# A change to a kernel

A Trainium2 kernel in raw Bass. Each change is traced through the code before it is run; then its result is given, and at the end why.

## The inputs

From the reference program:

~~~python
kernel_name = 'mk_audio_tower_d4_tok_audfeat256_r4_b3e719'
~~~

The reference program's inputs, by name, type and shape:

~~~text
x: float32 [16, 250, 64]
L0_tok_W_qry: float32 [64, 64]
L0_tok_W_key: float32 [64, 64]
L0_tok_v: float32 [64]
L0_tok_b: float32 [64]
L0_attn_Wq: float32 [64, 64]
L0_attn_bq: float32 [64]
L0_attn_Wk: float32 [64, 64]
L0_attn_bk: float32 [64]
L0_attn_Wv: float32 [64, 64]
L0_attn_bv: float32 [64]
L0_ffn_attention_mask: float32 [8, 1, 1, 1024]
L0_ffn_wr: float32 [64, 1]
L0_ffn_br: float32 [1]
L0_ffn_w1: float32 [64, 256]
L0_ffn_b1: float32 [256]
L0_ffn_w2: float32 [256, 64]
L0_ffn_b2: float32 [64]
L1_attn_Wqkv: float32 [192, 64]
L1_attn_bqkv: float32 [192]
L1_attn_Wproj: float32 [64, 64]
L1_attn_bproj: float32 [64]
L1_attn_temperature: float32 [1, 8, 1, 1]
L1_ffn_Wr: float32 [64, 64]
L1_ffn_br: float32 [64]
L1_ffn_W1: float32 [64, 64, 128]
L1_ffn_b1: float32 [64, 128]
L1_ffn_W2: float32 [64, 128, 64]
L1_ffn_b2: float32 [64, 64]
L2_attn_W_Q: float32 [64, 64]
L2_attn_W_K: float32 [64, 64]
L2_attn_W_V: float32 [64, 64]
L2_ffn_Wr: float32 [64, 8]
L2_ffn_br: float32 [8]
L2_ffn_W1: float32 [8, 64, 64]
L2_ffn_b1: float32 [8, 64]
L2_ffn_g1: float32 [8, 64]
L2_ffn_be1: float32 [8, 64]
L2_ffn_m1: float32 [8, 64]
L2_ffn_v1: float32 [8, 64]
L2_ffn_W2: float32 [8, 64, 64]
L2_ffn_b2: float32 [8, 64]
L2_ffn_g2: float32 [8, 64]
L2_ffn_be2: float32 [8, 64]
L2_ffn_m2: float32 [8, 64]
L2_ffn_v2: float32 [8, 64]
L2_ffn_Wo: float32 [8, 64, 64]
L2_ffn_bo: float32 [8, 64]
L3_attn_ln_gamma: float32 [64]
L3_attn_ln_beta: float32 [64]
L3_attn_Wq: float32 [64, 64]
L3_attn_bq: float32 [64]
L3_attn_Wk: float32 [64, 64]
L3_attn_bk: float32 [64]
L3_attn_Wv: float32 [64, 64]
L3_attn_bv: float32 [64]
L3_attn_Wpos: float32 [64, 64]
L3_attn_bpos: float32 [64]
L3_attn_Wo: float32 [64, 64]
L3_attn_bo: float32 [64]
L3_attn_u_bias: float32 [1, 4, 1, 16]
L3_attn_v_bias: float32 [1, 4, 1, 16]
L3_ffn_W1: float32 [64, 256]
L3_ffn_b1: float32 [256]
L3_ffn_Wg: float32 [256, 8]
L3_ffn_bg: float32 [8]
L3_ffn_Wd: float32 [8, 256, 64]
L3_ffn_bd: float32 [8, 64]
~~~

## The kernel

This version passes the check below. Parts that the changes do not touch are left out, as marked.

~~~python
from contextlib import ExitStack
import numpy as np
import concourse.bass as bass
from concourse import mybir
F32 = mybir.dt.float32
I32 = mybir.dt.int32
U32 = mybir.dt.uint32
BF16 = mybir.dt.bfloat16
ALU = mybir.AluOpType
ACT = mybir.ActivationFunctionType
AX = mybir.AxisListType
SEQS, FRAMES, FEAT, WINDOW = 16, 250, 64, 9
POS = FRAMES - WINDOW + 1
PAIRS = SEQS // 2
COLS = PAIRS * POS
TILE = POS // 2
TILES = 2 * PAIRS
CHUNK = 4 * TILE
# ... lines 19 to 24 left out
def tile(j):
    return slice(j * TILE, (j + 1) * TILE)
# ... lines 27 to 81 left out
def layer_norm(nc, name, h, x, w, ps):
    with Stage(nc, name) as s:
# ... lines 84 to 90 left out
        with nc.Block() as block:
# ... lines 92 to 115 left out
            def _(dve):
# ... lines 117 to 120 left out
                dve.reciprocal(rstd[:], std[:]).then_inc(rstd_ready, 1)
# ... lines 122 to 125 left out
def window_attention(nc, x_dram, h, w, ps):
    with Stage(nc, "win") as s:
        frames = s.sb("frames", [128, PAIRS, FRAMES])
        query = s.sb("query", [128, PAIRS, POS])
        key = s.sb("key", [128, PAIRS, FRAMES])
        hidden = s.sb("hidden", [128, WINDOW, PAIRS, POS])
        scores = s.sb("scores", [2 * WINDOW, COLS])
        token = s.sb("token", [TILE, TILES * 2, WINDOW])
        top = s.sb("top", [TILE, TILES * 2])
        total = s.sb("total", [TILE, TILES * 2])
# ... lines 136 to 140 left out
        turned, top_ready, less_top, exp_ready = s.sem("turned"), s.sem("top_ready"), s.sem("less_top"), s.sem("exp_ready")
        total_ready, inverse_ready, weight_ready = s.sem("total_ready"), s.sem("inverse_ready"), s.sem("weight_ready")
        rows_turned, rows_kept = s.sem("rows_turned"), s.sem("rows_kept")
        spread_ready, product_ready, added = s.sem("spread_ready"), s.sem("product_ready"), s.sem("added")
        with nc.Block() as block:
# ... lines 146 to 149 left out
            def _(pe):
# ... lines 151 to 166 left out
                for j in range(TILES):
                    pe.wait_ge(scores_kept, j // 4 + 1)
                    mm = pe.transpose(ps[4][0:TILE, 18 * j:18 * j + 18], scores[:, tile(j)], w["ident"][0:18, 0:18])
                mm.then_inc(turned, 1)
                pe.wait_ge(weight_ready, 1)
                for j in range(TILES):
                    mm = pe.transpose(ps[j // 4][0:18, tile(j % 4)], token[:, 2 * j:2 * j + 2, :], w["ident"][0:TILE, 0:TILE])
# ... lines 174 to 185 left out
            def _(act):
# ... lines 187 to 193 left out
                for c in range(CHUNKS):
                    act.wait_ge(scores_ready, c + 1)
                    act.activation(scores[:, chunk(c)], ps[c][0:18, :CHUNK], ACT.Copy).then_inc(scores_kept, 1)
                act.wait_ge(less_top, 1)
                act.activation(token[:], token[:], ACT.Exp).then_inc(exp_ready, 1)
                for c in range(CHUNKS):
                    act.wait_ge(rows_turned, c + 1)
                    act.activation(weight_rows[:, chunk(c)], ps[c][0:18, :CHUNK], ACT.Copy).then_inc(rows_kept, 1)
            @block.vector
            def _(dve):
                for c in range(CHUNKS):
                    dve.wait_ge(key_ready, c + 1)
                    dve.tensor_copy(key[:, 2 * c:2 * c + 2, :], ps[4 + c][:, :2 * FRAMES].rearrange("p (b n) -> p b n", b=2)).then_inc(key_kept, 1)
                dve.wait_ge(key_kept, CHUNKS)
                dve.wait_ge(query_kept, CHUNKS)
                for o in range(WINDOW):
                    dve.tensor_tensor(hidden[:, o], query[:], key[:, :, o:o + POS], ALU.add).then_inc(sum_ready, 1)
# ... lines 211 to 215 left out
                dve.wait_ge(exp_ready, 1)
                dve.tensor_reduce(total[:], token[:], AX.X, ALU.add).then_inc(total_ready, 1)
                dve.wait_ge(total_ready, 1)
                dve.reciprocal(top[:], total[:]).then_inc(inverse_ready, 1)
                dve.wait_ge(inverse_ready, 1)
# ... lines 221 to 239 left out
def batch_axis_attention(nc, h, x, w, ps):
    blocks, hd = 8, 8
    with Stage(nc, "mix") as s:
        pos_major = {n: s.sb(n + "_pos", [TILE, 2, blocks, SEQS, hd]) for n in ("query", "key", "value")}
        entry_major = {n: s.sb(n + "_entry", [128, COLS]) for n in ("query", "key", "value")}
        row_major = {n: s.sb(n + "_row", [TILE, TILES, 128]) for n in ("key", "value")}
        mixed = s.sb("mixed", [TILE, 2, SEQS, blocks, hd])
        top = s.sb("top", [TILE, 2 * blocks])
        total = s.sb("total", [TILE, 2 * blocks])
        inverse = s.sb("inverse", [TILE, 2 * blocks])
# ... lines 250 to 264 left out
        mixed_ready, mixed_kept, back_ready, h_ready = (s.sem(n) for n in ("mixed_ready", "mixed_kept", "back_ready", "h_ready"))
# ... lines 266 to 268 left out
        with nc.Block() as block:
            @block.tensor
            def _(pe):
# ... lines 272 to 275 left out
                def turn(name, first, ready):
                    for b in range(4):
                        for k in range(4):
                            src = pos_major[name][:, b // 2, 4 * (b % 2) + k].rearrange("p r j -> p (r j)")
                            mm = pe.transpose(ps[first + b][:, tile(k)], src, w["ident"][0:TILE, 0:TILE])
                        mm.then_inc(ready, 1)
                def turn_rows(name, first, ready):
                    for b in range(4):
                        for k in range(4):
                            mm = pe.transpose(ps[first + b][0:TILE, 128 * k:128 * k + 128], entry_major[name][:, tile(4 * b + k)], w["ident"])
                        mm.then_inc(ready, 1)
                pe.wait_ge(qkv_kept, 3 * TILES)
                turn("key", 0, key_entry_ready)
# ... lines 289 to 292 left out
                turn_rows("key", 0, key_row_ready)
# ... lines 294 to 296 left out
                for n in range(2):
                    pe.wait_ge(key_row_kept, 4)
                    for k in range(4):
                        for t in range(2):
                            i = 2 * (4 * n + k) + t
                            mm = pe.matmul(ps[n][:, 128 * k:128 * k + 128], row_major["key"][:, i], row_major["value"][:, i],
# ... lines 303 to 313 left out
                pe.wait_ge(mixed_kept, 4)
                pe.wait_ge(context_kept, 2)
                for j in range(TILES):
                    src = mixed[:, j % 2, 2 * (j // 2):2 * (j // 2) + 2].rearrange("p r h j -> p (r h j)")
                    mm = pe.transpose(ps[j // 4][:, tile(j % 4)], src, w["ident"][0:TILE, 0:TILE])
# ... lines 319 to 321 left out
            def _(act):
                for b in range(4):
                    act.wait_ge(key_entry_ready, b + 1)
                    act.activation(entries("key", b), ps[b][:, :CHUNK].rearrange("p (k c) -> p k c", k=4), ACT.Copy).then_inc(key_entry_kept, 1)
# ... lines 326 to 329 left out
                for g in range(blocks):
                    rows_ = entry_major["key"][:, g * POS:(g + 1) * POS]
                    act.activation(rows_, rows_, ACT.Exp, bias=key_top[:, g:g + 1], accum_out=key_total[:, g:g + 1]).then_inc(key_exp, 1)
                for b in range(4):
                    act.wait_ge(key_row_ready, b + 1)
                    act.activation(row_major["key"][:, 4 * b:4 * b + 4, :], ps[b][0:TILE, :].rearrange("p (k e) -> p k e", k=4), ACT.Copy).then_inc(key_row_kept, 1)
                for b in range(4):
                    act.wait_ge(q_entry_ready, b + 1)
                    act.activation(entries("query", b), ps[4 + b][:, :CHUNK].rearrange("p (k c) -> p k c", k=4), ACT.Copy).then_inc(q_entry_kept, 1)
                for n in range(2):
                    act.wait_ge(context_ready, n + 1)
                    act.activation(context[:, 4 * n:4 * n + 4, :], ps[n][:].rearrange("p (a n) -> p a n", a=4), ACT.Copy).then_inc(context_kept, 1)
            @block.vector
            def _(dve):
                for j in range(TILES):
                    dve.wait_ge(qkv_ready, j + 1)
                    for i, n in enumerate(("query", "key", "value")):
                        got = ps[j % 8][0:TILE, 128 * i:128 * i + 128].rearrange("p (a h j) -> p h a j", a=2, h=blocks)
                        bias = w["mix_qkvb"][0:TILE, 64 * i:64 * i + 64].rearrange("p (h j) -> p h j", h=blocks).unsqueeze(2).to_broadcast([TILE, blocks, 2, hd])
# ... lines 349 to 355 left out
                dve.tensor_reduce(key_top[:], entry_major["key"][:].rearrange("p (g n) -> p g n", n=POS), AX.X, ALU.max, negate=True).then_inc(key_top_ready, 1)
# ... lines 357 to 360 left out
                dve.tensor_reduce(total[:], wide, AX.X, ALU.add).then_inc(q_total, 1)
                dve.wait_ge(q_total, 1)
                dve.reciprocal(inverse[:], total[:]).then_inc(q_inverse, 1)
                dve.wait_ge(q_inverse, 1)
                dve.tensor_scalar(top[:], inverse[:], float(SEQS * hd) ** 0.5, None, ALU.mult).then_inc(q_inverse, 1)
                dve.wait_ge(key_exp, blocks)
                dve.reciprocal(key_inverse[:], key_total[:]).then_inc(key_inverse_ready, 1)
                dve.wait_ge(key_inverse_ready, 1)
                for g in range(blocks):
                    rows_ = entry_major["key"][:, g * POS:(g + 1) * POS]
# ... lines 371 to 376 left out
                for t in range(2):
                    for n in range(2):
                        dve.wait_ge(mixed_ready, 2 * t + n + 1)
                        dst = mixed[:, t, :, 4 * n:4 * n + 4].rearrange("p r h j -> p h r j")
                        dve.tensor_copy(dst, ps[4 + 2 * t + n][0:TILE, :].rearrange("p (h r j) -> p h r j", h=4, r=SEQS)).then_inc(mixed_kept, 1)
# ... lines 382 to 385 left out
def top_half_ffn(nc, h, x, w, ps):
    kept_tokens = max(1, int(0.5 * POS)) - 1
    with Stage(nc, "cap") as s:
# ... lines 389 to 402 left out
        with nc.Block() as block:
            @block.tensor
            def _(pe):
# ... lines 406 to 409 left out
                for b in range(8):
                    for k in range(4):
                        j = 4 * (b % 4) + k
                        mm = pe.transpose(ps[b][0:TILE, tile(k)], score[:, j, b // 4].unsqueeze(1).to_broadcast([TILE, TILE]), w["ident"][0:TILE, 0:TILE])
# ... lines 414 to 423 left out
                for c in range(CHUNKS):
                    for k in range(4):
                        mm = pe.transpose(ps[c][:, tile(k)], gate_wide[:, 4 * c + k].rearrange("p a f -> p (a f)"), w["ident"][0:TILE, 0:TILE])
# ... lines 427 to 435 left out
            def _(act):
# ... lines 437 to 440 left out
                for c in range(CHUNKS):
                    act.wait_ge(gate_spread, c + 1)
                    act.activation(gate_f[:, chunk(c)], ps[c][:, :CHUNK], ACT.Copy).then_inc(gate_kept, 1)
# ... lines 444 to 478 left out
def taylor_attention(nc, h, x, w, ps):
    heads, hd, feats, group = 8, 8, 45, 8
    eps = 1e-12
    scale = float(hd) ** 0.25
    seqs = 2 * TILES
    with Stage(nc, "tay") as s:
# ... lines 485 to 487 left out
        value = s.sb("value", [TILE, seqs, heads, hd + 1])
# ... lines 489 to 493 left out
        inverse = s.sb("inverse", [TILE, 2, 4 * heads])
        y = s.sb("y", [TILE, TILES, 2, heads, hd])
# ... lines 496 to 505 left out
        def products(eng, phi, n, done):
            flat = phi.rearrange("p a h f -> p (a h) f")
            at = 0
            for i in range(hd):
                k = hd - i
# ... lines 511 to 514 left out
        with nc.Block() as block:
            @block.tensor
            def _(pe):
# ... lines 518 to 521 left out
                pe.wait_ge(key_products, hd)
# ... lines 523 to 548 left out
                for col in range(seqs):
                    if col % group == 0:
                        pe.wait_ge(query_products, hd * (col // group + 1))
                    if col >= 4:
                        pe.wait_ge(turned_kept, col - 3)
                    for g in range(4):
                        mm = pe.transpose(ps[4 + col % 4][0:90, tile(g)],
                                          phi_q[:, (col // group) % 2, col % group, 2 * g:2 * g + 2].rearrange("p h f -> p (h f)"),
                                          w["ident"][0:TILE, 0:TILE])
# ... lines 558 to 563 left out
                for j in range(TILES):
                    mm = pe.transpose(ps[4 + j // 4][:, tile(j % 4)], y[:, j].rearrange("p a h e -> p (a h e)"), w["ident"][0:TILE, 0:TILE])
# ... lines 566 to 571 left out
            def _(act):
# ... lines 573 to 578 left out
                act.activation(value[:, :, :, 1:], vectors(2, 0, seqs), ACT.Copy, scale=1.0 / POS).then_inc(value_ready, 1)
                for col in range(seqs):
# ... lines 581 to 583 left out
                    act.activation(phi_t[:, col % 4], ps[4 + col % 4][0:90, :CHUNK].rearrange("p (g n) -> p g n", g=4), ACT.Copy).then_inc(turned_kept, 1)
                for c in range(CHUNKS):
                    act.wait_ge(back_ready, c + 1)
                    act.activation(y_f[:, chunk(c)], ps[4 + c][:, :CHUNK], ACT.Copy).then_inc(back_kept, 1)
            @block.vector
            def _(dve):
# ... lines 590 to 594 left out
                dve.tensor_reduce(norm2[:].rearrange("p i a h -> p (i a h)"), squares.rearrange("p i a (h e) -> p (i a h) e", e=hd), AX.X, ALU.add).then_inc(norm2_ready, 1)
# ... lines 596 to 598 left out
                dve.reciprocal(norm2[:], norm[:]).then_inc(norm_inverse, 1)
# ... lines 600 to 605 left out
                dve.tensor_tensor(phi_k[:, :, :, 36:44], vectors(1, 0, seqs), factor[:, 1].unsqueeze(3).to_broadcast([TILE, seqs, heads, hd]), ALU.mult).then_inc(key_unit, 1)
# ... lines 607 to 612 left out
                for p in range(PAIRS):
                    dve.wait_ge(y_ready, 4 * p + 4)
                    got = ps[p % 4][0:TILE, 0:288].rearrange("p (n e) -> p n e", e=hd + 1)
                    dve.reciprocal(inverse[:, p % 2].unsqueeze(2), got[:, :, 0:1]).then_inc(y_inverse, 1)
                    dve.wait_ge(y_inverse, p + 1)
                    dve.tensor_tensor(y[:, 2 * p:2 * p + 2].rearrange("p j a h e -> p (j a h) e"), got[:, :, 1:],
                                      inverse[:, p % 2].unsqueeze(2).to_broadcast([TILE, 4 * heads, hd]), ALU.mult).then_inc(y_kept, 1)
# ... lines 620 to 624 left out
            def _(pool):
# ... lines 626 to 632 left out
                for n in range(seqs // group):
# ... lines 634 to 636 left out
                    pool.tensor_tensor(phi_q[:, n % 2, :, :, 36:44], vectors(0, lo, group),
                                       factor[:, 0, lo:lo + group].unsqueeze(3).to_broadcast([TILE, group, heads, hd]), ALU.mult).then_inc(query_unit, 1)
                    pool.wait_ge(query_unit, n + 1)
                    products(pool, phi_q[:, n % 2], group, query_products)
def expert_routing(nc, x, w, ps, r):
    cols = 2 * TILES
    tokens = r["tokens"]
    with Stage(nc, "route") as s:
# ... lines 645 to 654 left out
        before = s.sb("before", [TILE, EXPERTS, cols], BF16)
        keep = s.sb("keep", [TILE, EXPERTS, cols], BF16)
        earlier = s.sb("earlier", [TILE, TILE], BF16)
# ... lines 658 to 683 left out
        with nc.Block() as block:
            @block.tensor
            def _(pe):
# ... lines 687 to 690 left out
                for j in range(TILES):
                    mm = pe.transpose(ps[4 + j // 4][0:TILE, 128 * (j % 4):128 * (j % 4) + 128], x[:, tile(j)], w["ident"])
# ... lines 693 to 703 left out
                pe.transpose(ps[4][0:1, 128:256], expert_col[:], w["ident"]).then_inc(expert_turned, 1)
                for half in range(2):
                    for d in range(2):
                        pe.wait_ge(hot_tiles, 4 * half + 3 + d)
                        for k in range(cols):
                            mm = pe.matmul(ps[5 + d][:, 0:128], lane_hot[:, k], (tile_high if d == 0 else tile_hot)[:, k],
                                           start=(half + k == 0), stop=(half == 1 and k == cols - 1))
# ... lines 711 to 713 left out
                for j in range(TILES):
                    mm = pe.transpose(ps[j // 4][:, tile(j % 4)], combine[:, 2 * j:2 * j + 2].rearrange("p a e -> p (a e)"), w["ident"][0:TILE, 0:TILE])
# ... lines 716 to 718 left out
            def _(act):
                act.activation(earlier[:], w["moe_tri"][0:TILE, :], ACT.Copy).then_inc(consts_ready, 1)
                act.activation(ones[:], w["moe_ones"][0:TILE, :], ACT.Copy).then_inc(consts_ready, 1)
                for b in range(4):
                    act.wait_ge(token_ready, b + 1)
                    act.activation(token_major[:, 8 * b:8 * b + 8].rearrange("p a f -> p (a f)"), ps[4 + b][0:TILE, :], ACT.Copy).then_inc(token_kept, 1)
# ... lines 725 to 727 left out
                act.activation(r["expert"][:], ps[4][0:1, 128:256], ACT.Copy).then_inc(expert_kept, 1)
                act.wait_ge(source_ready, 4)
                act.activation(low_digit[:], ps[6][:, 0:128], ACT.Copy).then_inc(low_kept, 1)
                for c in range(CHUNKS):
                    act.wait_ge(combine_turned, c + 1)
                    act.activation(r["combine_t"][:, chunk(c)], ps[c][:, :CHUNK], ACT.Copy).then_inc(combine_kept, 1)
            @block.vector
            def _(dve):
# ... lines 736 to 755 left out
                dve.reciprocal(r["gates"][:, 0], denominator[:]).then_inc(gates_ready, 1)
# ... lines 757 to 801 left out
                for half in range(2):
                    mine = slice(cols * half, cols * half + cols)
                    if half:
# ... lines 805 to 807 left out
                    dve.wait_ge(hot_tiles, 4 * half + 2)
                    dve.tensor_scalar(tile_high[:], tile_hot, w["moe_high"][0:TILE, :], None, ALU.mult).then_inc(hot_tiles, 1)
                    dve.wait_ge(hot_tiles, 4 * half + 3)
# ... lines 811 to 830 left out
def expert_tables(nc, w, ps, r, experts_in):
    ring, group = 8, 4
    with Stage(nc, "table") as s:
# ... lines 834 to 845 left out
        with nc.Block() as block:
# ... lines 847 to 854 left out
            def _(pe):
                pe.wait_ge(experts_in, 32)
                pe.wait_ge(ones_ready, 1)
                with pe.Fori(0, TABLE_TILES // ring) as i:
                    for g in range(2):
                        pe.wait_ge(gathered[g], 16 * group * i + 16 * group)
                        pe.sem_inc(rows_here, 1)
                        for k in range(group):
                            mm = pe.transpose(ps[g][0:FEAT, 128 * k:128 * k + 128], rows_in[:, group * g + k, :], w["ident"])
# ... lines 864 to 870 left out
                    for g in range(2):
                        pe.wait_ge(hidden_kept, 2 * i + g + 1)
                        for k in range(group):
                            mm = pe.transpose(ps[4 + g][:, 128 * k:128 * k + 128], hidden[:, group * g + k, :], w["ident"])
# ... lines 875 to 892 left out
            def _(act):
                with act.Fori(0, TABLE_TILES // ring) as i:
# ... lines 895 to 897 left out
                    for g in range(2):
                        act.wait_ge(out_ready, 2 * i + g + 1)
                        act.wait_ge(stored[g], 16 * i + 16)
                        act.activation(out[:, group * g:group * g + group, :], ps[6 + g][:, 0:group * FEAT].rearrange("p (k n) -> p k n", k=group), ACT.Copy).then_inc(out_kept, 1)
# ... lines 902 to 911 left out
def expert_sum(nc, h, w, ps, r):
    cols = 2 * TILES
    with Stage(nc, "sum") as s:
        rows_in = s.sb("rows_in", [TILE, cols, 2, FEAT])
        total = s.sb("total", [TILE, cols, FEAT])
        gathered = [s.sem(f"gathered{c}") for c in range(CHUNKS)]
        scaled, total_ready, out_ready, h_ready = s.sem("scaled"), s.sem("total_ready"), s.sem("out_ready"), s.sem("h_ready")
        with nc.Block() as block:
# ... lines 920 to 927 left out
            def _(dve):
                for c in range(CHUNKS):
# ... lines 930 to 934 left out
                    dve.tensor_tensor(total[:, mine], rows_in[:, mine, 0], rows_in[:, mine, 1], ALU.add).then_inc(total_ready, 1)
# ... lines 936 to 939 left out
            def _(pe):
                for c in range(CHUNKS):
                    pe.matmul(ps[c][:, :CHUNK], w["moe_b2"], r["combine_t"][:, chunk(c)], start=True, stop=False, skip_group_check=True)
                for c in range(CHUNKS):
                    pe.wait_ge(total_ready, c + 1)
                    for k in range(4):
                        j = 4 * c + k
                        mm = pe.matmul(ps[c][:, tile(k)], total[:, 2 * j:2 * j + 2].rearrange("p a f -> p (a f)"), w["ident"][0:TILE, 0:TILE],
# ... lines 948 to 968 left out
def retention(nc, h, x, w, ps):
    wide = POS + TILE
    with Stage(nc, "ret") as s:
        query = s.sb("query", [128, COLS])
        key = s.sb("key", [128, COLS])
# ... lines 974 to 978 left out
        with nc.Block() as block:
            @block.tensor
            def _(pe):
# ... lines 982 to 994 left out
                def scores(q):
# ... lines 996 to 998 left out
                    half = slice(64 * a, 64 * a + 64)
                    at = POS * p
                    pe.matmul(ps[4 + q % 4][0:TILE, 0:POS], key[half, tile(2 * p)], query[half, at:at + POS], start=True, stop=True)
                    pe.matmul(ps[4 + q % 4][0:TILE, POS:wide], key[half, tile(2 * p + 1)], query[half, at + TILE:at + POS], start=True, stop=True).then_inc(score_ready, 1)
# ... lines 1003 to 1008 left out
                for q in range(SEQS):
                    scores(q)
# ... lines 1011 to 1015 left out
            def _(act):
                for b in range(4):
                    act.wait_ge(value_ready, b + 1)
                    act.activation(value[:, 4 * b:4 * b + 4], ps[b][0:TILE, :].rearrange("p (k f) -> p k f", k=4), ACT.Copy).then_inc(value_kept, 1)
            @block.vector
            def _(dve):
                for i, dst in enumerate((query, key)):
# ... lines 1023 to 1040 left out
            def _(pool):
                for i, dst in enumerate((query, key)):
# ... lines 1043 to 1045 left out
def soft_mixture(nc, h, x, w, ps):
    experts = 8
    with Stage(nc, "mixture") as s:
# ... lines 1049 to 1052 left out
        total = s.sb("total", [TILE, 2])
        inverse = s.sb("inverse", [TILE, 2])
# ... lines 1055 to 1061 left out
        (feat_ready, logits_ready, gate_steps, exp_ready, gate_spread, gate_kept, gate_turned, gate_t_kept, bias_ready, bias_kept,
         root_ready, scale_steps, up_ready, up_kept, mid_ready, mid_kept, gated, out_ready, h_ready) = (s.sem(n) for n in (
             "feat_ready logits_ready gate_steps exp_ready gate_spread gate_kept gate_turned gate_t_kept bias_ready bias_kept "
# ... lines 1065 to 1069 left out
        with nc.Block() as block:
            @block.tensor
            def _(pe):
# ... lines 1073 to 1077 left out
                for b in range(4):
                    for k in range(4):
                        mm = pe.transpose(ps[4 + b][:, tile(k)], gate[:, k % 2, 2 * b + k // 2].unsqueeze(1).to_broadcast([TILE, 128]), w["ident"][0:TILE, 0:TILE])
                    mm.then_inc(gate_spread, 1)
                for t in range(2):
                    mm = pe.transpose(ps[1][0:experts, tile(t)], gate[:, t], w["ident"][0:TILE, 0:TILE])
# ... lines 1084 to 1109 left out
            def _(act):
# ... lines 1111 to 1113 left out
                act.activation(gate_tmp[:], gate_tmp[:], ACT.Exp).then_inc(exp_ready, 1)
                for b in range(4):
                    act.wait_ge(gate_spread, b + 1)
                    act.activation(gate_f[:, 2 * b:2 * b + 2].rearrange("p e n -> p (e n)"), ps[4 + b][:, :CHUNK], ACT.Copy).then_inc(gate_kept, 1)
                act.wait_ge(gate_turned, 1)
                act.activation(gate_t[:], ps[1][0:experts, 0:POS], ACT.Copy).then_inc(gate_t_kept, 1)
                act.wait_ge(bias_ready, 1)
                act.activation(bias[:], ps[2][:, 0:POS], ACT.Copy).then_inc(bias_kept, 1)
# ... lines 1122 to 1140 left out
            def _(dve):
                dve.tensor_reduce(feat[:], x[:].rearrange("q (p n) -> q n p", n=POS), AX.X, ALU.add).then_inc(feat_ready, 1)
                dve.wait_ge(root_ready, 2)
                dve.reciprocal(scale[:], root[:]).then_inc(scale_steps, 1)
# ... lines 1145 to 1160 left out
                dve.wait_ge(exp_ready, 1)
                dve.tensor_reduce(total[:], gate_tmp[:], AX.X, ALU.add).then_inc(gate_steps, 1)
                dve.wait_ge(gate_steps, 4)
                dve.reciprocal(inverse[:], total[:]).then_inc(gate_steps, 1)
                dve.wait_ge(gate_steps, 5)
                dve.tensor_tensor(gate[:], gate_tmp[:], inverse[:].unsqueeze(2).to_broadcast([TILE, 2, experts]), ALU.mult).then_inc(gate_steps, 1)
# ... lines 1167 to 1179 left out
def relative_attention(nc, h, x, w, ps):
    heads, hd, reach, near = 4, 16, 30, TILE + 29
    first_near = [0, POS - near]
    with Stage(nc, "rel") as s:
        xg = s.sb("xg", [128, COLS])
        query_u = s.sb("query_u", [128, heads, COLS])
        query_v = s.sb("query_v", [128, COLS])
        key = s.sb("key", [128, COLS])
        value = s.sb("value", [TILE, TILES, 128])
        turn_a = s.sb("turn_a", [128, heads, COLS])
# ... lines 1190 to 1197 left out
        near_b = [s.sb(f"near{t}", [TILE, 2, heads, POS]) for t in range(2)]
        scores = s.sb("scores", [TILE, 2, heads, POS])
        top = s.sb("top", [TILE, 2, heads])
        total = s.sb("total", [TILE, 2, heads])
        inverse = s.sb("inverse", [TILE, 2, heads])
        probs_t = s.sb("probs_t", [TILE, 2, 2, 4 * TILE])
        mixed = s.sb("mixed", [TILE, TILES, 2, heads, hd])
# ... lines 1205 to 1209 left out
        (dot_ready, near_ready, near_kept, far_added, score_kept, top_ready, exp_ready, prob_turned, prob_kept, mixed_ready,
         inverse_ready, mixed_kept, back_ready, back_kept, out_ready, h_ready) = (s.sem(n) for n in (
             "dot_ready near_ready near_kept far_added score_kept top_ready exp_ready prob_turned prob_kept mixed_ready "
             "inverse_ready mixed_kept back_ready back_kept out_ready h_ready").split())
        with nc.Block() as block:
            @block.tensor
            def _(pe):
# ... lines 1217 to 1220 left out
                for c in range(CHUNKS):
                    if c == 3:
                        pe.wait_ge(edge_steps, 1)
                    pe.matmul(ps[4 + c][:, :CHUNK], w["rel_k"], xg[:, chunk(c)], start=True, stop=True).then_inc(k_ready, 1)
                for b in range(4):
                    pe.wait_ge(k_kept, b + 1)
                    for k in range(4):
                        mm = pe.matmul(ps[4 + b][0:TILE, 128 * k:128 * k + 128], xg[:, tile(4 * b + k)], w["rel_v"], start=True, stop=True)
                    mm.then_inc(v_ready, 1)
                pe.wait_ge(q_kept, 5 * CHUNKS)
                pe.wait_ge(edge_steps, 5)
                for j in range(TILES):
                    mm = pe.matmul(ps[0][0:TILE, 24 * j:24 * j + 24], query_v[:, tile(j)], edge_wide[:].rearrange("p i e -> p (i e)"), start=True, stop=True)
                mm.then_inc(edge_ready, 1)
                pe.wait_ge(v_kept, 4)
                for n in range(heads * CHUNKS):
                    hh, c = n // CHUNKS, n % CHUNKS
                    if n >= 3:
                        pe.wait_ge(turn_scaled, 2 * (n - 3) + 2)
                    pe.matmul(ps[1 + 2 * (n % 3)][:, :CHUNK], w["rel_pos"][:, 128 * hh:128 * hh + 128], query_v[:, chunk(c)], start=True, stop=True)
                    pe.matmul(ps[2 + 2 * (n % 3)][:, :CHUNK], w["rel_pos_s"][:, 128 * hh:128 * hh + 128], query_v[:, chunk(c)], start=True, stop=True).then_inc(turn_ready, 1)
            @block.scalar
            def _(act):
                for c in range(CHUNKS):
                    act.activation(xg[:, chunk(c)], x[:, chunk(c)], ACT.Identity, scale=w["rel_gamma"], bias=w["rel_beta"]).then_inc(x_ready, 1)
                act.wait_ge(biases, 3)
                for c in range(CHUNKS):
                    act.wait_ge(q_ready, c + 1)
                    for hh in range(heads):
                        act.activation(query_u[:, hh, chunk(c)], ps[c][:, :CHUNK], ACT.Identity, scale=w["rel_head"][:, hh:hh + 1], bias=bias_u[:, hh:hh + 1]).then_inc(q_kept, 1)
                    act.activation(query_v[:, chunk(c)], ps[c][:, :CHUNK], ACT.Identity, scale=float(hd) ** -0.5, bias=bias_v[:]).then_inc(q_kept, 1)
            @block.vector
            def _(dve):
                dve.tensor_scalar(bias_u[:], w["rel_head"], w["rel_qu"][:, 0:1], None, ALU.mult).then_inc(biases, 1)
                dve.wait_ge(biases, 1)
                dve.scalar_tensor_tensor(bias_u[:], w["rel_head"], w["rel_qu"][:, 1:2], bias_u[:], ALU.mult, ALU.add).then_inc(biases, 1)
                dve.tensor_scalar(bias_v[:], w["rel_qu"][:, 0:1], w["rel_qu"][:, 2:3], float(hd) ** -0.5, ALU.add, ALU.mult).then_inc(biases, 1)
                dve.wait_ge(edge_w_ready, 1)
                dve.tensor_tensor(edge_w[:, 0:2], ps[7][:, 0:2], w["rel_posb"].to_broadcast([128, 2]), ALU.add).then_inc(edge_steps, 1)
                dve.tensor_copy(edge_w[:, 2:3], w["rel_posb"]).then_inc(edge_steps, 1)
                dve.wait_ge(edge_steps, 2)
                for i in range(3):
                    dve.tensor_scalar(edge_wide[:, i], w["rel_head8"], edge_w[:, i:i + 1], None, ALU.mult).then_inc(edge_steps, 1)
                for c in range(CHUNKS):
                    dve.wait_ge(k_ready, c + 1)
                    dve.tensor_scalar(key[:, chunk(c)], ps[4 + c][:, :CHUNK], w["rel_kb"], None, ALU.add).then_inc(k_kept, 1)
                for b in range(4):
                    dve.wait_ge(v_ready, b + 1)
                    dve.tensor_tensor(value[:, 4 * b:4 * b + 4], ps[4 + b][0:TILE, :].rearrange("p (k f) -> p k f", k=4),
                                      w["rel_vb"][0:TILE, :].unsqueeze(1).to_broadcast([TILE, 4, 128]), ALU.add).then_inc(v_kept, 1)
                dve.wait_ge(edge_ready, 1)
                dve.tensor_copy(edge[:].rearrange("p j i e -> p (j i e)"), ps[0][0:TILE, 0:24 * TILES]).then_inc(edge_kept, 1)
                dve.wait_ge(edge_kept, 1)
                dve.tensor_tensor(right[:], edge[:, :, 1], edge[:, :, 0], ALU.subtract).then_inc(edge_done, 1)
                dve.tensor_tensor(shift[:], edge[:, :, 0], edge[:, :, 2], ALU.subtract).then_inc(edge_done, 1)
                for n in range(heads * CHUNKS):
                    hh, c = n // CHUNKS, n % CHUNKS
                    dve.wait_ge(turn_ready, n + 1)
                    if n >= 2:
                        dve.wait_ge(turned, n - 1)
                    for k in range(2):
                        table = w["rel_t"][:, POS * k:POS * k + POS].unsqueeze(1).to_broadcast([128, 2, POS])
                        out = turn_a[:, hh, chunk(c)] if k == 0 else turn_b[:, n % 2]
                        dve.tensor_tensor(out.rearrange("p (b n) -> p b n", b=2), ps[1 + k + 2 * (n % 3)][:, :CHUNK].rearrange("p (b n) -> p b n", b=2),
                                          table, ALU.mult).then_inc(turn_scaled, 1)
                dve.wait_ge(edge_done, 2)
            @block.gpsimd
            def _(pool):
                for t in range(2):
                    pool.memset(near_b[t][:], 0.0).then_inc(zeroed, 1)
                for n in range(heads * CHUNKS):
                    hh, c = n // CHUNKS, n % CHUNKS
                    pool.wait_ge(turn_scaled, 2 * n + 2)
                    pool.tensor_tensor(turn_a[:, hh, chunk(c)], turn_a[:, hh, chunk(c)], turn_b[:, n % 2], ALU.add).then_inc(turned, 1)
                pool.wait_ge(zeroed, 2)
        units = 2 * SEQS
        unit = [(u // 4, u % 2, (u // 2) % 2) for u in range(units)]
        with nc.Block() as block:
            @block.tensor
            def _(pe):
# ... lines 1301 to 1325 stand in the diff
                    if u >= 2:
                        pe.wait_ge(mixed_kept, u - 1)
# ... lines 1328 to 1334 stand in the diff
                    if n < units:
                        dots(n)
                    if 1 <= n <= units:
                        turn_probs(n - 1)
                    if n >= 2:
                        mix(n - 2)
                pe.wait_ge(mixed_kept, units)
                for j in range(TILES):
                    mm = pe.transpose(ps[j // 4][:, tile(j % 4)], mixed[:, j].rearrange("p a h e -> p (a h e)"), w["ident"][0:TILE, 0:TILE])
                    if j % 4 == 3:
                        mm.then_inc(back_ready, 1)
                for c in range(CHUNKS):
                    pe.wait_ge(back_kept, c + 1)
                    pe.matmul(ps[4 + c][:, :CHUNK], w["rel_o"], mixed_f[:, chunk(c)], start=True, stop=True).then_inc(out_ready, 1)
            @block.scalar
            def _(act):
                def exps(u):
                    act.wait_ge(top_ready, 2 * u + 2)
                    for hh in range(heads):
                        row = scores[:, u % 2, hh]
                        act.activation(row, row, ACT.Exp, bias=top[:, u % 2, hh:hh + 1], accum_out=total[:, u % 2, hh:hh + 1]).then_inc(exp_ready, 1)
                def keep_probs(u):
                    for b in range(2):
# ... lines 1358 to 1364 stand in the diff
                    if n >= 1:
                        keep_probs(n - 1)
                for c in range(CHUNKS):
                    act.wait_ge(back_ready, c + 1)
                    act.activation(mixed_f[:, chunk(c)], ps[c][:, :CHUNK], ACT.Copy).then_inc(back_kept, 1)
            @block.vector
            def _(dve):
# ... lines 1372 to 1388 stand in the diff
                    dve.wait_ge(far_added, heads * (u + 1))
                    dve.tensor_tensor(scores[:, u % 2], scores[:, u % 2], near_b[t][:, (u // 4) % 2], ALU.add).then_inc(score_kept, 1)
                    dve.wait_ge(score_kept, u + 1)
                    if u >= 2:
                        dve.wait_ge(exp_ready, heads * (u - 1))
                    dve.tensor_reduce(top[:, u % 2], scores[:, u % 2], AX.X, ALU.max, negate=True).then_inc(top_ready, 2)
                def keep_mixed(u):
                    p, a, t = unit[u]
                    dve.wait_ge(exp_ready, heads * (u + 1))
# ... lines 1398 to 1410 stand in the diff
                dve.wait_ge(h_ready, CHUNKS)
def best_expert_ffn(nc, h, x, w, ps, out_dram):
    experts, blocks = 8, 2
    cols = 2 * TILES
    with Stage(nc, "top1") as s:
        hidden = s.sb("hidden", [128, blocks, 2, COLS])
        prob = s.sb("prob", [TILE, cols, experts])
        part = s.sb("part", [TILE, cols, experts])
        best = s.sb("best", [TILE, cols])
        total = s.sb("total", [TILE, cols])
        inverse = s.sb("inverse", [TILE, cols])
        gate_t = s.sb("gate_t", [experts, cols, TILE])
        scaled = s.sb("scaled", [TILE, 4, experts, FEAT])
        summed = s.sb("summed", [TILE, 2, FEAT])
        final = s.sb("final", [TILE, cols, FEAT])
        (up_ready, up_kept, logits_ready, steps, exp_ready, gate_turned, gate_kept, y_ready, y_scaled, rest_ready, y_summed,
         final_ready, stored) = (s.sem(n) for n in (
             "up_ready up_kept logits_ready steps exp_ready gate_turned gate_kept y_ready y_scaled rest_ready y_summed final_ready stored").split())
        with nc.Block() as block:
            @block.tensor
            def _(pe):
                for n in range(16):
                    c, m, a = n // 4, (n // 2) % 2, n % 2
                    if n >= 8:
                        pe.wait_ge(up_kept, n - 7)
                    half = slice(64 * a, 64 * a + 64)
                    pe.matmul(ps[n % 8][:, :CHUNK], w["top_1"][half, 128 * m:128 * m + 128], x[half, chunk(c)], start=True, stop=True).then_inc(up_ready, 1)
                pe.wait_ge(up_kept, 16)
                for col in range(cols):
                    j, a = col // 2, col % 2
                    for m in range(blocks):
                        mm = pe.matmul(ps[0][0:TILE, 8 * col:8 * col + 8], hidden[:, m, a, tile(j)], w["top_g"][:, 8 * m:8 * m + 8], start=(m == 0), stop=(m == 1))
                mm.then_inc(logits_ready, 1)
                def experts_of(n):
                    if n >= 4:
                        pe.wait_ge(y_scaled, n - 3)
                    for m in range(blocks):
                        mm = pe.matmul(ps[4 + n % 4][0:TILE, :], hidden[:, m, n % 2, tile(n // 2)], w["top_d"][:, 512 * m:512 * m + 512], start=(m == 0), stop=(m == 1))
                    mm.then_inc(y_ready, 1)
                for n in range(4):
                    experts_of(n)
                pe.wait_ge(steps, 10)
                for b in range(8):
                    if b >= 4:
                        pe.wait_ge(gate_kept, b - 3)
                    for k in range(4):
                        mm = pe.transpose(ps[b % 4][0:experts, tile(k)], prob[:, 4 * b + k], w["ident"][0:TILE, 0:TILE])
                    mm.then_inc(gate_turned, 1)
                pe.wait_ge(gate_kept, 8)
                for n in range(cols):
                    if n >= 4:
                        experts_of(n)
                        pe.wait_ge(final_ready, n - 3)
                    pe.matmul(ps[n % 4][0:TILE, 0:FEAT], gate_t[:, n], w["top_bd"][0:experts, :], start=True, stop=False)
                    pe.matmul(ps[n % 4][0:TILE, 0:FEAT], h[:, tile(n // 2)], w["ident"][:, 64 * (n % 2):64 * (n % 2) + 64], start=False, stop=True).then_inc(rest_ready, 1)
            @block.scalar
            def _(act):
                for n in range(16):
                    c, m, a = n // 4, (n // 2) % 2, n % 2
                    act.wait_ge(up_ready, n + 1)
                    act.activation(hidden[:, m, a, chunk(c)], ps[n % 8][:, :CHUNK], ACT.Gelu, bias=w["top_b1"][:, m:m + 1]).then_inc(up_kept, 1)
                act.wait_ge(steps, 3)
                act.activation(prob[:], prob[:], ACT.Exp).then_inc(exp_ready, 1)
                for b in range(8):
                    act.wait_ge(gate_turned, b + 1)
                    act.activation(gate_t[:, 4 * b:4 * b + 4], ps[b % 4][0:experts, :CHUNK].rearrange("p (k n) -> p k n", k=4), ACT.Copy).then_inc(gate_kept, 1)
            @block.vector
            def _(dve):
                wide = [TILE, cols, experts]
                dve.wait_ge(logits_ready, 1)
                dve.tensor_tensor(prob[:], ps[0][0:TILE, 0:8 * cols].rearrange("p (a e) -> p a e", e=experts), w["top_bg"][0:TILE, :].unsqueeze(1).to_broadcast(wide), ALU.add).then_inc(steps, 1)
                dve.wait_ge(steps, 1)
                dve.tensor_reduce(best[:], prob[:], AX.X, ALU.max).then_inc(steps, 1)
                dve.wait_ge(steps, 2)
                dve.tensor_tensor(prob[:], prob[:], best[:].unsqueeze(2).to_broadcast(wide), ALU.subtract).then_inc(steps, 1)
                dve.wait_ge(exp_ready, 1)
                dve.tensor_reduce(total[:], prob[:], AX.X, ALU.add).then_inc(steps, 1)
                dve.wait_ge(steps, 4)
                dve.reciprocal(inverse[:], total[:]).then_inc(steps, 1)
                dve.wait_ge(steps, 5)
                dve.tensor_tensor(prob[:], prob[:], inverse[:].unsqueeze(2).to_broadcast(wide), ALU.mult).then_inc(steps, 1)
# ... lines 1492 to 1498 left out
                dve.tensor_reduce(best[:], part[:], AX.X, ALU.min).then_inc(exp_ready, 1)
                dve.wait_ge(exp_ready, 2)
                dve.tensor_tensor(part[:], w["top_iota"][0:TILE, :].unsqueeze(1).to_broadcast(wide), best[:].unsqueeze(2).to_broadcast(wide), ALU.is_equal).then_inc(exp_ready, 1)
                dve.wait_ge(exp_ready, 3)
# ... lines 1503 to 1537 left out
def parts(i):
# ... lines 1539 to 1542 left out
    half = np.arange(128) // 64
    add(0, "ident", np.eye(128, dtype=f))
# ... lines 1545 to 1557 left out
    add(0, "mean", (half[:, None] == half[None, :]) / 64.0)
# ... lines 1559 to 1658 left out
    add(7, "rel_s", both(es))
# ... lines 1660 to 1671 left out
def pack(i):
    where, blocks, at, groups = {}, [], 0, {}
    for group, name, a in sorted(parts(i), key=lambda p: p[0]):
# ... lines 1675 to 1692 left out
        ps = [ctx.enter_context(nc.psum_tensor(f"bank{b}", [128, 512], F32)) for b in range(8)]
# ... lines 1694 to 1736 left out
~~~

## The check

Each version is built for the chip and then run in the instruction-level simulator with its race detector on. The run must end, and the outputs must be finite and agree with the reference within bounds. A version can fail by a data race, a semaphore race, a deadlock, NaN or inf, wrong values, a read of memory that it has not written, or a refusal by the build. The simulator fills memory that was never written with NaN and refuses most reads of bytes that still belong to an earlier tile.

## Change 1, to the kernel above

~~~diff
--- before.py
+++ after.py
@@ -1301,25 +1301,24 @@
                 def dots(u):
                     p, a, t = unit[u]
                     half = slice(64 * a, 64 * a + 64)
-                    if u:
-                        pe.wait_ge(near_kept, heads * u)
-                        pe.wait_ge(far_added, heads * u)
                     for hh in range(heads):
-                        mm = pe.matmul(ps[2 + hh // 2][0:TILE, near * (hh % 2):near * (hh % 2) + near], turn_a[half, hh, tile(2 * p + t)],
-                                       w["rel_s"][half, first_near[t]:first_near[t] + near], start=True, stop=True)
-                    mm.then_inc(near_ready, 1)
+                        if u and hh % 2 == 0:
+                            pe.wait_ge(near_kept, heads * (u - 1) + hh + 2)
+                        pe.matmul(ps[2 + hh // 2][0:TILE, near * (hh % 2):near * (hh % 2) + near], turn_a[half, hh, tile(2 * p + t)],
+                                  w["rel_s"][half, first_near[t]:first_near[t] + near], start=True, stop=True).then_inc(near_ready, 1)
                     for hh in range(heads):
-                        mm = pe.matmul(ps[hh // 2][0:TILE, POS * (hh % 2):POS * (hh % 2) + POS], query_u[half, hh, tile(2 * p + t)],
-                                       key[half, POS * p:POS * p + POS], start=True, stop=True)
-                    mm.then_inc(dot_ready, 1)
+                        if u and hh % 2 == 0:
+                            pe.wait_ge(far_added, heads * (u - 1) + hh + 2)
+                        pe.matmul(ps[hh // 2][0:TILE, POS * (hh % 2):POS * (hh % 2) + POS], query_u[half, hh, tile(2 * p + t)],
+                                  key[half, POS * p:POS * p + POS], start=True, stop=True).then_inc(dot_ready, 1)
                 def turn_probs(u):
                     for b in range(2):
-                        if u:
-                            pe.wait_ge(prob_kept, 2 * (u - 1) + b + 1)
+                        if 2 * u + b >= 3:
+                            pe.wait_ge(prob_kept, 2 * u + b - 2)
                         for k in range(4):
                             if k % 2 == 0:
                                 pe.wait_ge(exp_ready, heads * u + 2 * b + k // 2 + 1)
-                            mm = pe.transpose(ps[4 + b][0:TILE, tile(k)], scores[:, u % 2, 2 * b + k // 2, tile(k % 2)], w["ident"][0:TILE, 0:TILE])
+                            mm = pe.transpose(ps[(4, 5, 7)[(2 * u + b) % 3]][0:TILE, tile(k)], scores[:, u % 2, 2 * b + k // 2, tile(k % 2)], w["ident"][0:TILE, 0:TILE])
                         mm.then_inc(prob_turned, 1)
                 def mix(u):
                     p, a, t = unit[u]
@@ -1328,7 +1327,7 @@
                     for hh in range(heads):
                         pe.wait_ge(prob_kept, 2 * u + hh // 2 + 1)
                         for k in range(2):
-                            mm = pe.matmul(ps[6 + u % 2][0:TILE, hd * hh:hd * hh + hd], probs_t[:, u % 2, hh // 2, tile(2 * (hh % 2) + k)],
+                            mm = pe.matmul(ps[6][0:TILE, 64 * (u % 2) + hd * hh:64 * (u % 2) + hd * hh + hd], probs_t[:, u % 2, hh // 2, tile(2 * (hh % 2) + k)],
                                            value[:, 2 * p + k, 64 * a + hd * hh:64 * a + hd * hh + hd], start=(k == 0), stop=(k == 1))
                     mm.then_inc(mixed_ready, 1)
                 for n in range(units + 2):
@@ -1358,7 +1357,7 @@
                         act.wait_ge(prob_turned, 2 * u + b + 1)
                         if u >= 2 and b == 0:
                             act.wait_ge(mixed_ready, u - 1)
-                        act.activation(probs_t[:, u % 2, b], ps[4 + b][0:TILE, :CHUNK], ACT.Copy).then_inc(prob_kept, 1)
+                        act.activation(probs_t[:, u % 2, b], ps[(4, 5, 7)[(2 * u + b) % 3]][0:TILE, :CHUNK], ACT.Copy).then_inc(prob_kept, 1)
                 for n in range(units + 1):
                     if n < units:
                         exps(n)
@@ -1372,17 +1371,17 @@
                 def keep_scores(u):
                     p, a, t = unit[u]
                     j, at = 2 * p + t, first_near[t]
-                    dve.wait_ge(near_ready, u + 1)
                     if u >= 4:
                         dve.wait_ge(score_kept, u - 3)
                     for hh in range(heads):
+                        dve.wait_ge(near_ready, heads * u + hh + 1)
                         dve.scalar_tensor_tensor(near_b[t][:, (u // 4) % 2, hh, at:at + near], ps[2 + hh // 2][0:TILE, near * (hh % 2):near * (hh % 2) + near],
                                                  shift[:, j, 4 * a + hh:4 * a + hh + 1], w["rel_near"][0:TILE, near * t:near * t + near],
                                                  ALU.subtract, ALU.mult).then_inc(near_kept, 1)
-                    dve.wait_ge(dot_ready, u + 1)
                     if u >= 2:
                         dve.wait_ge(prob_turned, 2 * (u - 1))
                     for hh in range(heads):
+                        dve.wait_ge(dot_ready, heads * u + hh + 1)
                         dve.scalar_tensor_tensor(scores[:, u % 2, hh], w["rel_right"][0:TILE, POS * t:POS * t + POS], right[:, j, 4 * a + hh:4 * a + hh + 1],
                                                  ps[hh // 2][0:TILE, POS * (hh % 2):POS * (hh % 2) + POS], ALU.mult, ALU.add).then_inc(far_added, 1)
                     dve.wait_ge(near_kept, heads * (u + 1))
@@ -1398,13 +1397,13 @@
                     dve.reciprocal(inverse[:, u % 2], total[:, u % 2]).then_inc(inverse_ready, 1)
                     dve.wait_ge(inverse_ready, u + 1)
                     dve.wait_ge(mixed_ready, u + 1)
-                    dve.tensor_tensor(mixed[:, 2 * p + t, a], ps[6 + u % 2][0:TILE, 0:64].rearrange("p (h e) -> p h e", h=heads),
+                    dve.tensor_tensor(mixed[:, 2 * p + t, a], ps[6][0:TILE, 64 * (u % 2):64 * (u % 2) + 64].rearrange("p (h e) -> p h e", h=heads),
                                       inverse[:, u % 2].unsqueeze(2).to_broadcast([TILE, heads, hd]), ALU.mult).then_inc(mixed_kept, 1)
                 for n in range(units + 2):
+                    if n < units:
+                        keep_scores(n)
                     if n >= 2:
                         keep_mixed(n - 2)
-                    if n < units:
-                        keep_scores(n)
                 for c in range(CHUNKS):
                     dve.wait_ge(out_ready, c + 1)
                     dve.scalar_tensor_tensor(h[:, chunk(c)], ps[4 + c][:, :CHUNK], w["rel_ob"], h[:, chunk(c)], ALU.add, ALU.add).then_inc(h_ready, 1)
~~~

### Trace

1. The hunks in order.
 - `dots`: whole-unit waits on `near_kept` and `far_added` become per-bank-pair waits. `near_ready` and `dot_ready` now rise once per head (banks 2, 3 and 0, 1).
 - `turn_probs`: banks 4, 5 become a rotation over 4, 5, 7, with a new `prob_kept` threshold.
 - `mix`: output moves from banks 6/7 to two 64-column halves of bank 6.
 - `keep_probs`: reads the rotated bank.
 - `keep_scores`: waits per head.
 - `keep_mixed`: reads the half of bank 6. In the DVE loop `keep_scores(n)` now runs before `keep_mixed(n - 2)`.

2. `dots` counts. For u=1, hh=0, `near_kept` must reach 4·0+0+2 = 2, so heads 0 and 1 of unit 0 have left bank 2. At hh=2 it must reach 4, so bank 3 is drained. For u=31 the thresholds are 122 and 124. `far_added` has the same numbers for banks 0 and 1. With TILE = 121, `near` is 150 and a pair takes 300 columns; POS = 242 and a pair takes 484, both within 512. Overwriting the previous unit is closed by these waits.

3. Does the reader stay off the bank while its second head is written? DVE waits `dve.wait_ge(near_ready, heads * u + hh + 1)`. For u=0, hh=0 that is 1, met when the first matmul into bank 2 ends. PE then issues hh=1 into bank 2, columns 150 to 299, with no wait in between, while DVE reads columns 0 to 149 of bank 2 on the same partitions. The old single increment after all four heads kept these apart. The Trainium skill's PSUM page says a TensorE write and a VectorE access in one bank and quadrant collide even at disjoint columns. The same shape holds for `dot_ready` with bank 0, where hh=0 is read beside the write of hh=1. This is an unordered bank conflict.

4. `turn_probs` rotation. Let k = 2u+b. The bank is (4,5,7)[k % 3], and its previous user is k−3. For k=3 the wait is `prob_kept` ≥ 1, so k=0 has been copied. For k=63 it is ≥ 61, so k=60 has been copied. `keep_probs` uses the same index and waits `prob_turned` ≥ k+1. Bank 7 was used in the earlier block by `k_ready`/`v_ready` work, drained there through `k_kept`/`v_kept`. The output matmuls into banks 4 to 7 come after `mixed_kept` reaches 32, which implies that all probability copies were made. The rotation holds.

5. `mix` into bank 6. `mix(u)` waits `mixed_kept` ≥ u−1, so unit u−2 has been read and the same half is free. Is `mix(u+1)` ordered against `keep_mixed(u)`, the other half of the same bank? `mix(1)` needs `mixed_kept` ≥ 0 only (no wait, since u<2) and `prob_kept` up to 4. `keep_mixed(0)` starts its read when `mixed_ready` ≥ 1. PE reaches `mix(1)` after `dots(3)` and `turn_probs(2)`. Those need `keep_scores(2)` and `exps(2)`, but neither needs `keep_mixed(0)`, which is behind `keep_scores(2)` on DVE. So the PE write to columns 64 to 127 and the DVE read of columns 0 to 63 of bank 6 have no order. That is a second bank conflict.

6. The DVE reorder: which buffers relied on `keep_mixed(n-2)` preceding `keep_scores(n)`? Take `total`, with two slots. ACT writes it: `accum_out=total[:, u % 2, hh:hh + 1]`, after `act.wait_ge(top_ready, 2 * u + 2)`. DVE reads it: `dve.reciprocal(inverse[:, u % 2], total[:, u % 2])`.
 - Before: at n=2 DVE ran `keep_mixed(0)`, waited `inverse_ready` ≥ 1, and only then `keep_scores(2)`, whose reduce raised `top_ready` to 6. `exps(2)` waits for 6, so slot 0 had been read.
 - After: at n=2 DVE runs `keep_scores(2)` first and raises `top_ready` to 6, then goes to `keep_mixed(0)`. ACT's `exps(2)` may write `total[:, 0]` at once, while the reciprocal of `total[:, 0]` for unit 0 is still to come.

7. Could another ACT wait close that? ACT's order is `exps(2)` at n=2, before `keep_probs(1)`. Ahead of it stands `keep_probs(0)`, which waits `prob_turned` only. No ACT wait names `inverse_ready` or `mixed_kept`. `keep_probs(2)` waits `mixed_ready` ≥ 1, a PE signal that comes too late and does not cover the DVE read. The reciprocal waits `exp_ready` ≥ 4, a lower bound that does not hold back `exps(2)`. So the write and the read of `total[:, 0]` are unordered, in plain SBUF bytes. The pattern repeats for every n from 2 to 31. The value could also be that of unit 2.

8. Other slots under the reorder. `scores[:, u % 2]` is guarded by `prob_turned` ≥ 2(u−1). `top` is guarded by `exp_ready` ≥ 4(u−1). `inverse[:, 0]` is written and read on DVE; the tensor_tensor of unit u−2 is covered by DVE's wait on `inverse_ready` in `keep_mixed(u - 1)`, which comes before the reciprocal of unit u. That is an ordered WAR within one queue, present before too; it adds nothing needed here.

9. Deadlock? `keep_scores(n)` waits `turn_probs(n-2)`, which sits after `dots(n-1)` and `mix(n-4)` on PE. `mix(n-4)` needs `keep_mixed(n-6)`, long issued. `turn_probs(n-2)` needs `prob_kept` 2n−5, from `keep_probs(n-3)`, which needs `mix(n-5)`. No cycle appears. Each altered semaphore has one incrementing engine and monotone thresholds.

10. Weighing. The per-head bank conflicts come earliest in the program, in unit 0. The `total` race at n=2 does not depend on bank granularity and no wait covers it. Both are the same class, and the race detector should report before any wrong value reaches the output. The forecast is a data race.

Verdict before the run: it fails with a data race (chance of passing: 3 in 100).

### Result

The version failed with a data race.

~~~text
PsumBankConflict: PSUM bank conflict (core 0): DVE READ(bank2) and the earlier PE WRITE(bank2) both use PSUM bank 2, partitions 0-31, and nothing orders them: the earlier instruction is PE instruction #2066 and engine DVE is only synchronized with PE instructions through #2065.
Prior Instruction I-5936 :  PE Matmult out=[dt.float32@bank2_set+150:[[512, 121], [1, 150]]] in=[dt.float32@weights2_set+2298:[[3324, 64], [1, 150]], dt.float32@rel_turn_a_set+1936:[[7744, 64], [1, 121]]] start_tensor_calc=True stop_tensor_calc=True tile_size=(64, 128) tile_position=(0, 0)  update:S[rel_near_ready]++1
Current Instruction I-7530 : DVE TensorScalarPtr wait:S[rel_near_ready]>=1 out=[dt.float32@rel_near0_set:[[1936, 121], [1, 150]]] in=[dt.float32@bank2_set:[[512, 121], [1, 150]], dt.float32@rel_shift_set:[[128, 121], [1, 1]], dt.float32@weights2_set+2540:[[3324, 121], [1, 150]]] op0=AluOpType.subtract reverse0=False op1=AluOpType.mult reverse1=False apply_transpose=False is_tensor_scalar_addr=False is_scalar_tensor_tensor=True is_tensor_tensor_scan=False negate_second_output=False  update:S[rel_near_kept]++1
~~~

## Trying a fix

Step 3 found it: `near_ready` at 1 frees I-7530 to read bank 2 while I-5936 still writes column 150 onward. `near_ready` and `dot_ready` must count a bank's second head. Steps 5 and 6 leave two further unordered pairs, on bank 6 and `total`; both need waits too.

~~~diff
--- before.py
+++ after.py
@@ -1323,6 +1323,6 @@
                 def mix(u):
                     p, a, t = unit[u]
-                    if u >= 2:
-                        pe.wait_ge(mixed_kept, u - 1)
+                    if u:
+                        pe.wait_ge(mixed_kept, u)
                     for hh in range(heads):
                         pe.wait_ge(prob_kept, 2 * u + hh // 2 + 1)
@@ -1350,4 +1350,6 @@
                 def exps(u):
                     act.wait_ge(top_ready, 2 * u + 2)
+                    if u >= 2:
+                        act.wait_ge(inverse_ready, u - 1)
                     for hh in range(heads):
                         row = scores[:, u % 2, hh]
@@ -1375,5 +1377,5 @@
                         dve.wait_ge(score_kept, u - 3)
                     for hh in range(heads):
-                        dve.wait_ge(near_ready, heads * u + hh + 1)
+                        dve.wait_ge(near_ready, heads * u + hh - hh % 2 + 2)
                         dve.scalar_tensor_tensor(near_b[t][:, (u // 4) % 2, hh, at:at + near], ps[2 + hh // 2][0:TILE, near * (hh % 2):near * (hh % 2) + near],
                                                  shift[:, j, 4 * a + hh:4 * a + hh + 1], w["rel_near"][0:TILE, near * t:near * t + near],
@@ -1382,5 +1384,5 @@
                         dve.wait_ge(prob_turned, 2 * (u - 1))
                     for hh in range(heads):
-                        dve.wait_ge(dot_ready, heads * u + hh + 1)
+                        dve.wait_ge(dot_ready, heads * u + hh - hh % 2 + 2)
                         dve.scalar_tensor_tensor(scores[:, u % 2, hh], w["rel_right"][0:TILE, POS * t:POS * t + POS], right[:, j, 4 * a + hh:4 * a + hh + 1],
                                                  ps[hh // 2][0:TILE, POS * (hh % 2):POS * (hh % 2) + POS], ALU.mult, ALU.add).then_inc(far_added, 1)
~~~

Each score bank is now read after both its heads are written, `mix(u)` follows the read by `keep_mixed(u - 1)`, and `exps(u)` follows the reciprocal of unit u-2. The new risk is deadlock. `keep_mixed(u - 1)` needs `mix(u - 1)` and `keep_scores(u + 1)`, both reachable before `mix(u)`; the reciprocal of u-2 needs `exps(u - 2)` and, through `keep_mixed(u - 3)`, `mix(u - 3)`. No cycle closes, so a pass is likely. Chance of passing: 90 in 100.

The patched version passed the check.

The pass confirms that the patched waits leave no conflict and no deadlock in the simulator; the patched version was not run on a chip. The patch cures the fault. It gives up the read of a bank's first head beside the write of its second, and the overlap of `mix(u)` with the read of unit u-1; one shared bank allows neither. The rotation, the per-pair waits and the DVE order stay. The hunks for bank 6 and `total` are not proven singly.

## Why change 1 failed

The deciding rule is in the Trainium skill's PSUM page: two engines may not use one bank and quadrant at once, whatever the columns. Before the change `dve.wait_ge(near_ready, u + 1)` counted whole units, so every write of the unit into banks 2 and 3 had ended.

A chip would be harmed wherever the two accesses overlap in time: the page measured `PSUM_COLLISION` for such a pair, and colliding readers mostly get wrong data.

The trace in hindsight. Step 3 decided it.

The failing run stopped before the conflicts of steps 5 and 6 could show, and the patched version guards both, so neither was run alone. Both follow from the printed lines: before the patch no wait ordered `mix(u + 1)` after the read by `keep_mixed(u)`, or `exps(u)` after the reciprocal of unit u-2.

Step 8 found the reuse of `inverse` ordered and "present before too". DVE's wait on `inverse_ready` in `keep_mixed(u - 1)` already orders it, and in the patched version a second line does too: `keep_mixed(u - 1)` waits for `mix(u - 1)`, which now first waits for `mixed_kept` at u-1, a count that takes in unit u-2, and the reciprocal of unit u comes later on DVE.

To carry over. When a semaphore is split from one increment per group to one per matmul, check whether a later matmul that nothing holds back writes the same PSUM bank and 32-partition quadrant that the released reader is using; disjoint columns do not separate them.
